# A change to a kernel

A Trainium2 kernel in Tile for eight cores. Each change is traced through the code before it is run; then its result is given, and at the end why.

## The inputs

From the reference program:

~~~python
kernel_name = 'mk_seq_preln_d2_jaxref_r8_156705'
~~~

The reference program's inputs, by name, type and shape, before any split over the cores:

~~~text
L0_attn_x: bfloat16 [2, 512, 512]
L0_attn_Wq: bfloat16 [512, 512]
L0_attn_Wk: bfloat16 [512, 128]
L0_attn_Wv: bfloat16 [512, 128]
L0_attn_Wo: bfloat16 [512, 512]
L0_ffn_w1q: bfloat16 [1376, 128]
L0_ffn_a1: bfloat16 [2, 512]
L0_ffn_b1: bfloat16 [1376, 2]
L0_ffn_w3q: bfloat16 [1376, 128]
L0_ffn_a3: bfloat16 [2, 512]
L0_ffn_b3: bfloat16 [1376, 2]
L0_ffn_w2q: bfloat16 [512, 344]
L0_ffn_a2: bfloat16 [2, 1376]
L0_ffn_b2: bfloat16 [512, 2]
L1_attn_wq: bfloat16 [512, 4096]
L1_attn_wk: bfloat16 [512, 1024]
L1_attn_wv: bfloat16 [512, 1024]
L1_attn_wo: bfloat16 [4096, 512]
L1_ffn_w_gate_up: bfloat16 [2752, 512]
L1_ffn_w_down: bfloat16 [512, 1376]
~~~

## The kernel

This version passes the check below.

~~~python
import numpy as np
import ml_dtypes
import concourse.bass as bass
from concourse import mybir
A = mybir.AluOpType
AF = mybir.ActivationFunctionType
BF = mybir.dt.bfloat16
F32 = mybir.dt.float32
NPBF = ml_dtypes.bfloat16
ALL8 = ("core_a", "core_b", "hbm")
GROUPS = [list(range(8))]
NEG = -1.0e30
EPS = 1e-5
QLEAD, WOLEAD = 9, 15.6
PREP0, PREP1 = 3, 3
KO = [0, 512, 896, 1152]
def input_shard_spec():
    return {
        "L0_attn_x": ("core_a", None, None),
        "L1_attn_wq": (None, ALL8),
        "L1_attn_wk": (None, ALL8),
        "L1_attn_wv": (None, ALL8),
        "L1_ffn_w_gate_up": (ALL8, None),
        "L1_ffn_w_down": (ALL8, None),
    }
def _tables():
    t = np.arange(512, dtype=np.float32)
    inv0 = (1.0 / 500000.0 ** (np.arange(0, 16, 2, dtype=np.float32) / 16)).astype(np.float32)
    f0 = t[:, None] * inv0[None, :]
    c0, s0 = np.cos(f0), np.sin(f0)
    rope0 = np.concatenate([c0, c0, s0, -s0], axis=1).astype(np.float32)
    HD = 128
    inv = 1.0 / 500000.0 ** (np.arange(0, HD, 2, dtype=np.float64) / HD)
    wl = 2.0 * np.pi / inv
    smooth = (1024 / wl - 1.0) / (4.0 - 1.0)
    sc = np.where(wl > 1024.0, inv / 8.0, inv)
    mid = (wl <= 1024.0) & (wl >= 256.0)
    sc = np.where(mid, (1 - smooth) * inv / 8.0 + smooth * inv, sc).astype(np.float32)
    f1 = sc[:, None] * t[None, :]
    cos1 = np.concatenate([np.cos(f1), np.cos(f1)], axis=0)
    sin1 = np.concatenate([np.sin(f1), -np.sin(f1)], axis=0)
    own = np.zeros((8, 128, 32), np.float32)
    msk = np.zeros((8, 128, 128), np.float32)
    for c in range(8):
        j = c % 4
        for i in range(4):
            for r in range(32):
                own[c, i * 32 + r] = rope0[i * 128 + 32 * j + r]
        for r in range(32):
            row = np.where(np.arange(128) > 32 * j + r, NEG, 0.0)
            for h in range(4):
                msk[c, h * 32 + r] = row
    mask1 = np.where(np.arange(128)[None, :] > np.arange(128)[:, None], NEG, 0.0)
    return dict(
        rope0=rope0,
        own=own.reshape(1024, 32),
        msk=msk.reshape(1024, 128).astype(NPBF),
        cs1=np.stack([cos1, sin1], axis=1).reshape(128, 1024).astype(NPBF),
        cst=np.concatenate([np.eye(128), np.kron(np.ones((4, 4)), np.eye(32)), mask1], axis=1).astype(NPBF),
    )
def kernel(tc, ins, outs):
    nc = tc.nc
    out = outs[0]
    T = _tables()
    d_rope0 = nc.inline_tensor(T["rope0"], name="rope0_tab")
    d_own = nc.inline_tensor(T["own"], name="own_tab")
    d_msk = nc.inline_tensor(T["msk"], name="msk_tab")
    d_cs1 = nc.inline_tensor(T["cs1"], name="cs1_tab")
    d_cst = nc.inline_tensor(T["cst"], name="cst_tab")
    x = ins["L0_attn_x"]
    from contextlib import ExitStack
    def after(inst, prev, why):
        tc.add_manual_dep(
            inst.ins, prev.ins.name,
            mybir.DependencyInfo(mybir.DependencyClass.Sync, mybir.DependencyReason.DATA), reason=why,
        )
    with ExitStack() as es:
        es.enter_context(nc.allow_low_precision(reason="bf16 operands, fp32 accumulation"))
        es.enter_context(nc.allow_non_contiguous_dma(reason="tiny lora factors"))
        P = es.enter_context(tc.sbuf_pool(name="persist", bufs=1))
        W = es.enter_context(tc.sbuf_pool(name="work", bufs=2))
        psA = es.enter_context(tc.psum_pool(name="psA", bufs=3))
        psB = es.enter_context(tc.psum_pool(name="psB", bufs=2))
        psC = es.enter_context(tc.psum_pool(name="psC", bufs=2))
        psP = es.enter_context(tc.psum_pool(name="psP", bufs=1))
        def pA():
            return psA.tile([128, 512], F32, name="pA")
        def pB():
            return psB.tile([128, 512], F32, name="pB")
        def pC():
            return psC.tile([128, 512], F32, name="pC")
        def pCb():
            return psC.tile([128, 1024], BF, name="pC")
        def pP():
            return psP.tile([128, 512], F32, name="pP")
        def pPb():
            return psP.tile([128, 1024], BF, name="pP")
        pid = nc.partition_id()
        xb = P.tile([128, 4, 512], BF, name="xb", tag="e0")
        xo = P.tile([128, 512], BF, name="xo")
        cst = P.tile([128, 384], BF, name="cst")
        ident, A32, mask1 = cst[:, 0:128], cst[:, 128:256], cst[:, 256:384]
        for i in range(4):
            eng = nc.sync if i % 2 == 0 else nc.scalar
            eng.dma_start(out=xb[:, i, :], in_=x[0, i * 128 : (i + 1) * 128, :])
        nc.scalar.dma_start(out=cst[:], in_=d_cst[:])
        wkv = P.tile([128, 4, 256], BF, name="wkv")
        nc.sync.dma_start(out=wkv[:, :, 0:128], in_=ins["L0_attn_Wk"].rearrange("(c p) d -> p c d", p=128))
        nc.scalar.dma_start(out=wkv[:, :, 128:256], in_=ins["L0_attn_Wv"].rearrange("(c p) d -> p c d", p=128))
        rope0 = P.tile([128, 4, 32], F32, name="rope0")
        nc.sync.dma_start(out=rope0[:], in_=d_rope0.rearrange("(i p) f -> p i f", p=128))
        wq0 = P.tile([128, 4, 512], BF, name="wq0", tag="e2")
        nc.sync.dma_start(out=wq0[:], in_=ins["L0_attn_Wq"].rearrange("(c p) d -> p c d", p=128))
        ropeo = P.tile([128, 32], F32, name="ropeo")
        mt0 = P.tile([128, 512], BF, name="mt0")
        maskB = mt0[:, 384:512]
        half = P.tile([128, 4], F32, name="half")
        mp = P.tile([128, 4, 4, 128], BF, name="mp", tag="hlb")
        Va = P.tile([128, 4, 8, 17], BF, name="Va")
        mt1 = P.tile([128, 512], BF, name="mt1")
        u4 = P.tile([128, 128], BF, name="u4")
        u2 = P.tile([128, 128], BF, name="u2")
        with tc.manual_schedule(engines={nc.gpsimd.engine}):
            nc.gpsimd.memset(half[:], -0.5)
            nc.gpsimd.memset(mp[:], 0.0)
            nc.gpsimd.memset(Va[:, :, :, 16:17], 1.0)
            nc.gpsimd.memset(mt0[:, 0:384], 0.0)
            nc.gpsimd.memset(u4[:], 0.0)
            nc.gpsimd.memset(u2[:], 0.0)
            nc.gpsimd.memset(mt1[:, 0:384], 0.0)
            nc.gpsimd.dma_start(out=ropeo[:], in_=d_own[bass.ds(pid * 128, 128), :])
            nc.gpsimd.dma_start(out=maskB, in_=d_msk[bass.ds(pid * 128, 128), :])
        wgu_s = P.tile([128, 3, 512], BF, name="wgu_s", tag="k3")
        wgu = ins["L1_ffn_w_gate_up"]
        nc.sync.dma_start(out=wgu_s[:, 0:2, :], in_=wgu[0:256, :].rearrange("(t p) d -> p t d", p=128))
        nc.sync.dma_start(out=wgu_s[0:88, 2, :], in_=wgu[256:344, :])
        wd_s = P.tile([64, 1376], BF, name="wd_s", tag="k4")
        nc.sync.dma_start(out=wd_s[:], in_=ins["L1_ffn_w_down"][:, :])
        w13 = P.tile([128, 2, 11, 128], BF, name="w13", tag="e5")
        for g, nm in enumerate(("L0_ffn_w1q", "L0_ffn_w3q")):
            nc.sync.dma_start(out=w13[:, g, 0:10, :], in_=ins[nm][0:1280, :].rearrange("(t p) d -> p t d", p=128))
            nc.sync.dma_start(out=w13[0:96, g, 10, :], in_=ins[nm][1280:1376, :])
        w2s = P.tile([128, 4, 344], BF, name="w2s")
        nc.sync.dma_start(out=w2s[:], in_=ins["L0_ffn_w2q"].rearrange("(t p) f -> p t f", p=128))
        offs = nc.sync.snap((nc.sync.partition_id() % 4) * 32)
        for i in range(4):
            nc.sync.dma_start(out=xo[32 * i : 32 * i + 32, :], in_=x[0, bass.ds(offs + i * 128, 32), :])
        wo0 = P.tile([128, 4, 512], BF, name="wo0", tag="e3")
        wo0v = ins["L0_attn_Wo"].rearrange("(k h d) n -> k h d n", k=8, h=4)
        for k in range(8):
            nc.sync.dma_start(out=wo0[16 * k : 16 * k + 16, :, :], in_=wo0v[k].rearrange("h d n -> d h n"))
        a13 = P.tile([4, 512], BF, name="a13")
        for g, (na, nb) in enumerate((("L0_ffn_a1", "L0_ffn_b1"), ("L0_ffn_a3", "L0_ffn_b3"))):
            nc.sync.dma_start(out=a13[2 * g : 2 * g + 2, :], in_=ins[na][:, :])
        a2s = P.tile([2, 1376], BF, name="a2s")
        b2t = P.tile([128, 512], BF, name="b2t")
        nc.vector.memset(b2t[:], 0.0)
        nc.sync.dma_start(out=a2s[:], in_=ins["L0_ffn_a2"][:, :])
        nc.sync.dma_start(out=b2t[0:2, :], in_=ins["L0_ffn_b2"].rearrange("f c -> c f"))
        wq1 = P.tile([128, 4, 512], BF, name="wq1")
        nc.sync.dma_start(out=wq1[:], in_=ins["L1_attn_wq"].rearrange("(c p) d -> p c d", p=128))
        wkv1 = P.tile([128, 4, 256], BF, name="wkv1")
        nc.sync.dma_start(out=wkv1[:, :, 0:128], in_=ins["L1_attn_wk"].rearrange("(c p) d -> p c d", p=128))
        nc.sync.dma_start(out=wkv1[:, :, 128:256], in_=ins["L1_attn_wv"].rearrange("(c p) d -> p c d", p=128))
        cs1 = P.tile([128, 2, 512], BF, name="cs1")
        nc.sync.dma_start(out=cs1[:], in_=d_cs1.rearrange("p (c t) -> p c t", c=2))
        wo1t = P.tile([128, 32, 512], BF, name="wo1t")
        wov = ins["L1_attn_wo"].rearrange("(h p) n -> p h n", p=128)
        def wo1(hd):
            return wo1t[:, hd, :]
        zt = P.tile([128, 512], BF, name="zt", tag="e4")
        nc.vector.memset(zt[:], 0.0)
        Kp = P.tile([128, 4, 8, 32], BF, name="Kp", tag="k0")
        nc.vector.memset(Kp[:], 0.0)
        nc.vector.memset(Kp[:, :, :, 16:17], -1.0)
        Qp = P.tile([128, 2, 4, 4, 32], BF, name="Qp", tag="k1")
        nc.vector.memset(Qp[:], 0.0)
        Va1 = P.tile([128, 2, 4, 128], BF, name="Va1")
        def layernorm(src, dst):
            st = W.tile([128, 6], F32, name="st", bufs=4)
            mv = W.tile([128, 2], F32, name="mv", bufs=4)
            rs = W.tile([128, 1], F32, name="rs", bufs=4)
            nc.vector.bn_stats(out=st[:], in_=src)
            nc.vector.bn_aggr(out=mv[:], in_=st[:])
            nc.vector.tensor_scalar(rs[:], mv[:, 1:2], EPS, None, op0=A.add)
            nc.gpsimd.tensor_tensor(rs[:], rs[:], half[:, 0:1], op=A.pow)
            nc.vector.tensor_scalar(dst, src, mv[:, 0:1], rs[:], op0=A.subtract, op1=A.mult)
        def transpose4(src, dst, eng):
            pt = pCb()
            for c in range(4):
                nc.tensor.transpose(pt[:, c * 128 : (c + 1) * 128], src[:, c * 128 : (c + 1) * 128], ident)
            pv = pt[:, 0:512].rearrange("p (c t) -> p c t", c=4)
            if eng == "v":
                nc.vector.tensor_copy(dst, pv)
            else:
                nc.scalar.copy(dst, pv)
        def warm(n, lhsT, rhs):
            wf = psP.tile([128, 512], F32, name="pP")
            for _ in range(n):
                nc.tensor.matmul(wf[:], lhsT=lhsT, rhs=rhs, start=True, stop=True)
        warm(18, zt[:, 0:128], zt[:])
        xT = P.tile([128, 4, 512], BF, name="xT", tag="e1")
        xoT = P.tile([128, 4, 128], BF, name="xoT")
        KTt = P.tile([128, 2, 512], BF, name="KTt", tag="hla")
        KT = [KTt[:, g, :] for g in range(2)]
        QTz = P.tile([128, 2, 4, 512], BF, name="QTz", tag="qz")
        for q in range(4):
            nc.scalar.copy(QTz[:, 0, q], zt[:])
        mv0 = P.tile([128, 4, 2], F32, name="mv0")
        rs0 = P.tile([128, 4], F32, name="rs0")
        for i2 in range(2):
            for i in (2 * i2, 2 * i2 + 1):
                st = W.tile([128, 6], F32, name="st", bufs=4)
                nc.vector.bn_stats(out=st[:], in_=xb[:, i, :])
                nc.vector.bn_aggr(out=mv0[:, i, :], in_=st[:])
            i = 2 * i2
            nc.vector.tensor_scalar(rs0[:, i : i + 2], mv0[:, i : i + 2, 1], EPS, None, op0=A.add)
            pw_i = nc.gpsimd.tensor_tensor(rs0[:, i : i + 2], rs0[:, i : i + 2], half[:, 0:2], op=A.pow)
        for q in range(4):
            late = nc.gpsimd.memset(QTz[:, 1, q], 0.0)
            after(late, pw_i, "behind the first layernorm")
        for i2 in range(2):
            kv = pA()
            for ii in range(2):
                i = 2 * i2 + ii
                xn = W.tile([128, 512], BF, name="xn", tag="xn", bufs=5)
                nc.vector.tensor_scalar(xn[:], xb[:, i, :], mv0[:, i, 0:1], rs0[:, i : i + 1], op0=A.subtract, op1=A.mult)
                transpose4(xn, xT[:, :, i * 128 : (i + 1) * 128], "s" if ii == 0 else "v")
                for c in range(4):
                    nc.tensor.matmul(kv[:, ii * 256 : ii * 256 + 256], lhsT=xT[:, c, i * 128 : (i + 1) * 128], rhs=wkv[:, c, :], start=(c == 0), stop=(c == 3))
            kvv = kv[:].rearrange("p (i v k d) -> p i v k d", i=2, v=2, k=8)
            t1 = W.tile([128, 512], F32, name="rt1", tag="f32", bufs=4)
            t2 = W.tile([128, 512], F32, name="rt2", tag="f32", bufs=4)
            t1v = t1[:, 0:256].rearrange("p (i k d) -> p i k d", i=2, k=8)
            t2v = t2[:, 0:256].rearrange("p (i k d) -> p i k d", i=2, k=8)
            tab = rope0[:, 2 * i2 : 2 * i2 + 2, :]
            nc.vector.tensor_tensor(t1v, kvv[:, :, 0], tab[:, :, 0:16].unsqueeze(2).to_broadcast([128, 2, 8, 16]), op=A.mult)
            nc.vector.tensor_tensor(t2v, kvv[:, :, 0], tab[:, :, 16:32].unsqueeze(2).to_broadcast([128, 2, 8, 16]), op=A.mult)
            kd = Kp[:, 2 * i2 : 2 * i2 + 2]
            nc.gpsimd.tensor_tensor(kd[..., 0:8], t1v[..., 0:8], t2v[..., 8:16], op=A.add)
            nc.gpsimd.tensor_tensor(kd[..., 8:16], t1v[..., 8:16], t2v[..., 0:8], op=A.add)
            nc.scalar.copy(Va[:, 2 * i2 : 2 * i2 + 2, :, 0:16], kvv[:, :, 1])
        jv = nc.vector.snap((nc.vector.partition_id() % 4) * 32)
        for c in range(4):
            xo_i = nc.vector.tensor_copy(
                xoT[:, c, :].rearrange("p (i r) -> p i r", i=4),
                xT[:, c, :].rearrange("p (i t) -> p i t", i=4)[:, :, bass.ds(jv, 32)],
            )
        qps = pA()
        for c in range(4):
            nc.tensor.matmul(qps[:], lhsT=xoT[:, c, :], rhs=wq0[:, c, :], start=(c == 0), stop=(c == 3))
        qv = qps[:].rearrange("p (n d) -> p n d", n=32)
        t1 = W.tile([128, 512], F32, name="rt1", tag="f32", bufs=4)
        t2 = W.tile([128, 512], F32, name="rt2", tag="f32", bufs=4)
        t1v = t1[:].rearrange("p (n d) -> p n d", n=32)
        t2v = t2[:].rearrange("p (n d) -> p n d", n=32)
        nc.vector.tensor_tensor(t1v, qv, ropeo[:, 0:16].unsqueeze(1).to_broadcast([128, 32, 16]), op=A.mult)
        nc.vector.tensor_tensor(t2v, qv, ropeo[:, 16:32].unsqueeze(1).to_broadcast([128, 32, 16]), op=A.mult)
        for g in range(2):
            qd = Qp[:, g].rearrange("p h s d -> p s h d")
            w1 = t1v[:, 16 * g : 16 * g + 16, :].rearrange("p (s h) d -> p s h d", h=4)
            w2 = t2v[:, 16 * g : 16 * g + 16, :].rearrange("p (s h) d -> p s h d", h=4)
            eng = nc.vector if g == 0 else nc.gpsimd
            eng.tensor_tensor(qd[..., 0:8], w1[..., 0:8], w2[..., 8:16], op=A.add)
            q_add = eng.tensor_tensor(qd[..., 8:16], w1[..., 8:16], w2[..., 0:8], op=A.add)
        b13 = P.tile([128, 2, 1376], BF, name="b13", tag="e0")
        late = nc.gpsimd.memset(b13[:], 0.0)
        after(late, q_add, "behind the rotary adds")
        for g, nb in enumerate(("L0_ffn_b1", "L0_ffn_b3")):
            nc.sync.dma_start(out=b13[2 * g : 2 * g + 2, g, :], in_=ins[nb].rearrange("f c -> c f"))
        nc.gpsimd.tensor_copy(mt1[:, 384:512], mask1)
        for g in range(2):
            pt = pCb()
            for i in range(4):
                nc.tensor.transpose(pt[:, i * 128 : (i + 1) * 128], Kp[:, i, 4 * g : 4 * g + 4, :], ident)
            nc.scalar.copy(KT[g], pt[:, 0:512])
            pq = pCb()
            for h in range(4):
                nc.tensor.transpose(pq[:, h * 128 : (h + 1) * 128], Qp[:, g, h, :, :], ident)
            for q in range(4):
                rows = slice(32 * q, 32 * q + 32)
                dst = QTz[rows, g, q, :].rearrange("p (i h r) -> p h i r", i=4, h=4)
                src = pq[rows, 0:512].rearrange("p (h i r) -> p h i r", h=4, i=4)
                if q % 2 == 0:
                    qt_ev = nc.vector.tensor_copy(dst, src)
                    q_ev = qt_ev if g == 0 else q_ev
                else:
                    nc.scalar.copy(dst, src)
        for i in range(4):
            warm(2, ident, xT[:, :, i * 128 : i * 128 + 128])
        def gather(dst, src, pattern):
            with tc.collective(replica_groups=GROUPS, shared_outs=[dst], sems=1) as cc:
                (recv,) = cc.sems
                n = cc.remote_dma_broadcast_einops(dst, src, remote_sem=recv, repeat=pattern)
                cc.wait_inc(recv, n, acquire=[dst])
        cn = P.tile([128, 4, 8, 16], BF, name="cn")
        steps = []
        def at(key, fn):
            steps.append((key, len(steps), fn))
        sps, pms, cps, PTs = {}, {}, {}, {}
        FP = [(3, 0), (0, 0), (3, 1), (0, 1), (2, 0), (1, 0), (2, 1), (1, 1)]
        SP = [(kt, q) for kt in range(4) for q in range(2)]
        def emit_s(p, k):
            i, qq = FP[k]
            sp = sps[p, k] = pA()
            nc.tensor.matmul(sp[:, 0 : (i + 1) * 128], lhsT=QTz[:, p // 2, 2 * (p % 2) + qq, i * 128 : i * 128 + 128], rhs=KT[p // 2][:, 0 : (i + 1) * 128], start=True, stop=True)
        def emit_max(p, k):
            i, qq = FP[k]
            N, q = (i + 1) * 128, 2 * (p % 2) + qq
            scr = W.tile([128, 512], BF, name="scr", tag="qb", bufs=3)
            nc.vector.tensor_tensor_reduce(
                out=scr[:, 0:N], in0=sps[p, k][:, 0:N], in1=mt0[:, 512 - N : 512], scale=1.0, scalar=-3.0e38,
                op0=A.add, op1=A.max, accum_out=mp[:, p, i, 32 * q + 16 : 32 * q + 17],
            )
        def emit_mt(p, i):
            if i == 3:
                pms[p] = pCb()
            nc.tensor.transpose(pms[p][:, i * 128 : (i + 1) * 128], mp[:, p, i, :], ident)
        def emit_add(p):
            for q in (2 * (p % 2), 2 * (p % 2) + 1):
                rows = slice(32 * q, 32 * q + 32)
                nc.vector.tensor_tensor(QTz[rows, p // 2, q, :], QTz[rows, p // 2, q, :], pms[p][rows, 0:512], op=A.add)
        def emit_exp(p, k):
            kt, qq = SP[k]
            N, q, g = 512 - 128 * kt, 2 * (p % 2) + qq, p // 2
            if kt == 0:
                PTs[p, qq] = W.tile([128, 1280], BF, name="PT0", tag="PT", bufs=4)
            st = pA() if p == 3 and k % 2 else pB()
            nc.tensor.matmul(st[:, 0:N], lhsT=KT[g][:, kt * 128 : (kt + 1) * 128], rhs=QTz[:, g, q, kt * 128 : 512], start=True, stop=False)
            nc.tensor.matmul(st[:, 0:128], lhsT=mt0[:, 384:512], rhs=ident, start=False, stop=True)
            nc.scalar.activation(PTs[p, qq][:, KO[kt] : KO[kt] + N], st[:, 0:N], AF.Exp, scale=0.25)
        def emit_av(p, qq):
            if qq == 0:
                cps[p] = pC()
            for i in range(4):
                o = (qq * 4 + i) * 17
                for kt in range(i + 1):
                    nc.tensor.matmul(cps[p][:, o : o + 17], lhsT=PTs[p, qq][:, KO[kt] + (i - kt) * 128 : KO[kt] + (i - kt + 1) * 128],
                                     rhs=Va[:, kt, 2 * p + qq, :], start=(kt == 0), stop=(kt == i))
        def emit_norm(p):
            cpv = cps[p][:, 0:136].rearrange("p (s i d) -> p s i d", s=2, i=4)
            rec = W.tile([128, 2, 4, 1], F32, name="rec0")
            nc.vector.reciprocal(rec[:], cpv[:, :, :, 16:17])
            for qq in range(2):
                nc.vector.tensor_tensor(cn[:, :, 2 * p + qq, :], cpv[:, qq, :, 0:16], rec[:, qq, :, :].to_broadcast([128, 4, 16]), op=A.mult)
        for p in range(4):
            for k in range(8):
                at(8 * p + k - 2.5, lambda p=p, k=k: emit_s(p, k))
                at(8 * p + k, lambda p=p, k=k: emit_max(p, k))
                last = p == 3
                at(8 * p + 10 + k + 0.1, lambda p=p, k=k: emit_exp(p, k))
            for i, k in ((3, 2), (0, 3), (2, 6), (1, 7)):
                at(8 * p + k + 0.7, lambda p=p, i=i: emit_mt(p, i))
            at(8 * p + 9.2, lambda p=p: emit_add(p))
            at(8 * p + 19.2, lambda p=p: emit_av(p, 0))
            at(8 * p + 19.7, lambda p=p: emit_av(p, 1))
            at(8 * p + 21.2, lambda p=p: emit_norm(p))
        pre1 = P.tile([128, 4, 344], BF, name="pre1")
        pre1d = P.tile([128, 11, 64], BF, name="pre1d")
        nc.gpsimd.memset(pre1d[:, 10, :], 0.0)
        Wgu1t = P.tile([128, 4, 2784], BF, name="Wgu1")
        Wgu1 = Wgu1t
        nc.gpsimd.memset(Wgu1t[:, :, 2752:2784], 0.0)
        Wd1 = P.tile([128, 11, 512], BF, name="Wd1")
        def prep_gu(c2):
            pw = pPb()
            for cc in range(2):
                c = c2 * 2 + cc
                for t, M in enumerate((128, 128, 88)):
                    o = cc * 344 + t * 128
                    nc.tensor.transpose(pw[:, o : o + M], wgu_s[0:M, t, c * 128 : (c + 1) * 128], ident[0:M, 0:M])
            nc.scalar.copy(pre1[:, 2 * c2 : 2 * c2 + 2, :], pw[:, 0:688].rearrange("p (c f) -> p c f", c=2))
        def prep_d():
            pw = pPb()
            for it in range(11):
                M = min(128, 1376 - it * 128)
                nc.tensor.transpose(pw[0:M, it * 64 : it * 64 + 64], wd_s[:, it * 128 : it * 128 + M], ident[0:64, 0:64])
            nc.scalar.mul(pre1d[:, 0:10, :], pw[:, 0:640].rearrange("p (c f) -> p c f", f=64), 0.5)
            nc.scalar.mul(pre1d[0:96, 10, :], pw[0:96, 640:704], 0.5)
        w1T = P.tile([128, 2, 1376], BF, name="w1T")
        w2T = P.tile([128, 3, 512], BF, name="w2T")
        aT = P.tile([128, 4, 4], BF, name="aT")
        a2T = P.tile([128, 4, 3, 2], BF, name="a2T")
        def prep_w1(g, lo, hi):
            pw = pPb()
            for it in range(lo, hi):
                M = min(128, 1376 - it * 128)
                nc.tensor.transpose(pw[:, (it - lo) * 128 : (it - lo) * 128 + M], w13[0:M, g, it, :], ident[0:M, 0:M])
            n = min(hi * 128, 1376) - lo * 128
            nc.scalar.copy(w1T[:, g, lo * 128 : lo * 128 + n], pw[:, 0:n])
        def prep_w2(t):
            M = (128, 128, 88)[t]
            pw = pPb()
            for k in range(4):
                nc.tensor.transpose(pw[0:M, k * 128 : k * 128 + 128], w2s[:, k, t * 128 : t * 128 + M], ident)
            nc.scalar.mul(w2T[0:M, t, :], pw[0:M, 0:512], 0.5)
        def prep_a():
            pw = pPb()
            for c in range(4):
                nc.tensor.transpose(pw[:, 4 * c : 4 * c + 4], a13[:, c * 128 : c * 128 + 128], ident[0:4, 0:4])
            for q in range(4):
                for t, M in enumerate((128, 128, 88)):
                    o = 16 + (q * 3 + t) * 2
                    nc.tensor.transpose(pw[0:M, o : o + 2], a2s[:, q * 344 + t * 128 : q * 344 + t * 128 + M], ident[0:2, 0:2])
            nc.scalar.copy(aT[:], pw[:, 0:16].rearrange("p (c f) -> p c f", c=4))
            a2v = pw[:, 16:40].rearrange("p (q t f) -> p q t f", q=4, t=3)
            nc.scalar.copy(a2T[:, :, 0:2, :], a2v[:, :, 0:2, :])
            nc.scalar.copy(a2T[0:88, :, 2, :], a2v[0:88, :, 2, :])
        preps = [lambda: prep_gu(0), lambda: prep_gu(1), prep_d]
        for g in range(2):
            for lo, hi in ((0, 6), (6, 11)):
                preps.append(lambda g=g, lo=lo, hi=hi: prep_w1(g, lo, hi))
        preps += [lambda: prep_w2(0), lambda: prep_w2(1), lambda: prep_w2(2), prep_a]
        for k in range(5):
            at(k + 0.3, lambda: warm(1, ident, xT[:, :, 0:128]))
        for n, fn in enumerate(preps):
            at(PREP0 + PREP1 * n + 0.4, fn)
        with tc.manual_schedule(engines={nc.tensor.engine, nc.vector.engine}):
            for _, _, fn in sorted(steps, key=lambda x: x[:2]):
                fn()
        with tc.collective(replica_groups=GROUPS, shared_outs=[Wgu1[:, :, 0:2752], Wd1[:]], sems=2) as cc:
            r1, r2 = cc.sems
            n1 = cc.remote_dma_broadcast_einops(Wgu1[:, :, 0:2752], pre1[:], remote_sem=r1, repeat="R p c f -> S p c (R f)")
            n2 = cc.remote_dma_broadcast_einops(Wd1[:], pre1d[:], remote_sem=r2, repeat="R p c f -> S p c (R f)")
            cc.wait_inc(r1, n1, acquire=[Wgu1[:, :, 0:2752]])
            cc.wait_inc(r2, n2, acquire=[Wd1[:]])
        nc.sync.dma_start(out=wo1t[:, 0:16, :], in_=wov[:, 0:16, :])
        nc.sync.dma_start(out=wo1t[:, 16:32, :], in_=wov[:, 16:32, :])
        pt = pCb()
        for i in range(4):
            nc.tensor.transpose(pt[:, i * 128 : (i + 1) * 128], cn[:, i, :, :], ident)
        cT = P.tile([128, 4, 4, 32], BF, name="cT")
        nc.vector.tensor_copy(cT[:].rearrange("p h i r -> p i h r"), pt[:, 0:512].rearrange("p (i h r) -> p i h r", i=4, h=4))
        op = pC()
        nc.tensor.matmul(op[:], lhsT=ident, rhs=xo[:], start=True, stop=False)
        for h in range(4):
            nc.tensor.matmul(op[:], lhsT=cT[:, h, :, :], rhs=wo0[:, h, :], start=False, stop=(h == 3))
        warm(4, wo0[:, 0, 0:128], cT[:])
        def norm_and_split(ps, nm, tag):
            st = W.tile([128, 6], F32, name="st", bufs=4)
            mv = W.tile([128, 2], F32, name="mv", bufs=4)
            rs = W.tile([128, 1], F32, name="rs", bufs=4)
            nc.vector.bn_stats(out=st[:], in_=ps[:])
            xs_ = W.tile([128, 512], F32, name="xf32", tag="f32", bufs=4)
            nc.scalar.copy(xs_[:], ps[:])
            nc.vector.bn_aggr(out=mv[:], in_=st[:])
            nc.vector.tensor_scalar(rs[:], mv[:, 1:2], EPS, None, op0=A.add)
            pw = nc.gpsimd.tensor_tensor(rs[:], rs[:], half[:, 0:1], op=A.pow)
            xn = W.tile([128, 512], BF, name="xn", tag="xn", bufs=5)
            nc.vector.tensor_scalar(xn[:], xs_[:], mv[:, 0:1], rs[:], op0=A.subtract, op1=A.mult)
            hl = P.tile([128, 2, 512], BF, name=nm, tag=tag)
            hi = nc.gpsimd.tensor_copy(hl[:, 0, :], xs_[:])
            after(hi, pw, "behind the rstd on the same engine")
            nc.gpsimd.tensor_tensor(hl[:, 1, :], xs_[:], hl[:, 0, :], op=A.subtract)
            return xn, hl
        xn, hl1 = norm_and_split(op, "hl1", "hla")
        pt = pCb()
        for c in range(4):
            nc.tensor.transpose(pt[:, c * 128 : (c + 1) * 128], xn[:, c * 128 : (c + 1) * 128], ident)
        xnT = W.tile([128, 4, 128], BF, name="fxT", bufs=1)
        nc.vector.tensor_copy(xnT[:], pt[:, 0:512].rearrange("p (c t) -> p c t", c=4))
        px = pC()
        for c in range(4):
            nc.tensor.matmul(px[:, 0:128], lhsT=xn[:, c * 128 : (c + 1) * 128], rhs=ident, start=(c == 0), stop=(c == 3))
        xsT = P.tile([128, 128], BF, name="xsT")
        nc.scalar.copy(xsT[:], px[:, 0:128])
        pu = pC()
        for c in range(4):
            nc.tensor.matmul(pu[0:4, 0:128], lhsT=aT[:, c, :], rhs=xnT[:, c, :], start=(c == 0), stop=(c == 3))
        nc.scalar.mul(u4[0:4, :], pu[0:4, 0:128], 0.5)
        yp = pP()
        nc.tensor.matmul(yp[:], lhsT=ident, rhs=hl1[:, 0, :], start=True, stop=False)
        nc.tensor.matmul(yp[:], lhsT=ident, rhs=hl1[:, 1, :], start=False, stop=False)
        h0 = P.tile([128, 3, 4, 128], BF, name="h0", tag="k3")
        hs = P.tile([128, 3, 128], BF, name="hs")
        def swiglu(gp, up, dst, M, n):
            th = W.tile([128, 512], BF, name="th", tag="qb", bufs=3)
            nc.scalar.activation(th[0:M, 0:n], gp[0:M, 0:n], AF.Tanh, scale=0.5)
            ub = W.tile([128, 512], BF, name="ub", tag="qt1", bufs=3)
            nc.scalar.copy(ub[0:M, 0:n], up[0:M, 0:n])
            tg = W.tile([128, 512], BF, name="tg", tag="qt2", bufs=3)
            nc.vector.scalar_tensor_tensor(tg[0:M, 0:n], th[0:M, 0:n], 1.0, gp[0:M, 0:n], op0=A.add, op1=A.mult)
            nc.vector.tensor_tensor(dst, tg[0:M, 0:n], ub[0:M, 0:n], op=A.mult)
        for t, M in enumerate((128, 128, 88)):
            gp, up = pA(), pB()
            for g, ps in ((0, gp), (1, up)):
                for q in range(4):
                    o = q * 344 + t * 128
                    nc.tensor.matmul(ps[0:M, q * 128 : q * 128 + 128], lhsT=w1T[:, g, o : o + M], rhs=xsT[:], start=True, stop=False)
                    nc.tensor.matmul(ps[0:M, q * 128 : q * 128 + 128], lhsT=b13[:, g, o : o + M], rhs=u4[:], start=False, stop=True)
            swiglu(gp, up, h0[0:M, t].rearrange("p q n -> p (q n)"), M, 512)
            ht = W.tile([128, 2, 128], BF, name="ht")
            nc.vector.tensor_tensor(ht[0:M], h0[0:M, t, 0:2, :], h0[0:M, t, 2:4, :], op=A.add)
            nc.vector.tensor_tensor(hs[0:M, t, :], ht[0:M, 0, :], ht[0:M, 1, :], op=A.add)
        pu = pC()
        for t, M in enumerate((128, 128, 88)):
            for q in range(4):
                nc.tensor.matmul(pu[0:2, 0:128], lhsT=a2T[0:M, q, t, :], rhs=h0[0:M, t, q, :], start=(t == 0 and q == 0), stop=(t == 2 and q == 3))
        nc.scalar.mul(u2[0:2, :], pu[0:2, 0:128], 0.25)
        for t, M in enumerate((128, 128, 88)):
            nc.tensor.matmul(yp[:], lhsT=hs[0:M, t, :], rhs=w2T[0:M, t, :], start=False, stop=False)
        nc.tensor.matmul(yp[:], lhsT=u2[:], rhs=b2t[:], start=False, stop=True)
        xn, hl2 = norm_and_split(yp, "hl2", "hlb")
        xs = P.tile([128, 4, 128], BF, name="xs")
        transpose4(xn, xs[:], "v")
        xg = P.tile([128, 16, 8, 32], BF, name="xg", tag="xgfin")
        xsv = xs[:].rearrange("p c (i r) -> p (c i) r", r=32)
        with tc.collective(replica_groups=GROUPS, shared_outs=[xg[:]], sems=1) as cc:
            n = cc.remote_dma_broadcast_einops(xg[:, 0:8], xsv[:, 0:8], remote_sem=cc.sems[0], repeat="R p f r -> S p f R r")
            n += cc.remote_dma_broadcast_einops(xg[:, 8:16], xsv[:, 8:16], remote_sem=cc.sems[0], repeat="R p f r -> S p f R r")
            cc.wait_inc(cc.sems[0], n, acquire=[xg[:]])
        wf = pC()
        for _ in range(16):
            nc.tensor.matmul(wf[:, 0:256], lhsT=wo0[:, 0, 0:128], rhs=hs[:, 0:2, :], start=True, stop=True)
        KT1 = P.tile([128, 2, 512], BF, name="KT1", tag="k0")
        QT1q = P.tile([128, 4, 2, 512], BF, name="QT1q", tag="qz")
        QT1 = [QT1q[:, h] for h in range(4)]
        def xview(b, c):
            return xg[:, 4 * c : 4 * c + 4, 4 * b : 4 * b + 4, :]
        sendt = [P.tile([128, 2, 8, 128], BF, name="send01", tag="e0"), P.tile([128, 2, 8, 128], BF, name="send23", tag="e1")]
        recvt = [P.tile([128, 2, 8, 128], BF, name="recv01", tag="e3"), P.tile([128, 2, 8, 128], BF, name="recv23", tag="e5")]
        send = [sendt[h // 2][:, h % 2] for h in range(4)]
        recv = [recvt[h // 2][:, h % 2] for h in range(4)]
        SC1 = float(1.0 / np.sqrt(128.0))
        wop = pP()
        steps = []
        pss, qbs, t1s, sps, nms, lss, sms, pes, pts, rcs, rbs, cps, PTs = ({} for _ in range(13))
        def proj(key, tag, wsl, b, dst, pool, mul=None, add=None):
            mul, add = mul or nc.gpsimd, add or nc.gpsimd
            def mm(c0):
                if c0 == 0:
                    pss[tag] = pool()
                for c in (c0, c0 + 1):
                    nc.tensor.matmul(pss[tag][:], lhsT=wsl(c), rhs=xview(b, c), start=(c == 0), stop=(c == 3))
            def evac():
                qb = W.tile([128, 512], BF, name="qb", tag="qb", bufs=3)
                nc.scalar.copy(qb[:], pss[tag][:])
                t1 = W.tile([128, 512], BF, name="qt1", tag="qt1", bufs=3)
                mul.tensor_tensor(t1[:], qb[:], cs1[:, 0, :], op=A.mult)
                qbs[tag], t1s[tag] = qb, t1
            def rot():
                qb = qbs[tag]
                t2 = W.tile([128, 512], BF, name="qt2", tag="qt2", bufs=3)
                nc.vector.tensor_tensor(t2[0:64, :], qb[64:128, :], cs1[64:128, 1, :], op=A.mult)
                nc.vector.tensor_tensor(t2[64:128, :], qb[0:64, :], cs1[0:64, 1, :], op=A.mult)
                add.tensor_tensor(dst, t1s[tag][:], t2[:], op=A.add)
            at(key, lambda: mm(0))
            at(key + 0.5, lambda: mm(2))
            at(key + 1.1, evac)
            at(key + 1.8, rot)
        def v_proj(b):
            vp = pB()
            for i in range(4):
                for c in range(4):
                    nc.tensor.matmul(vp[:, i * 128 : (i + 1) * 128], lhsT=xg[:, 4 * c + i, 4 * b : 4 * b + 4, :].rearrange("p R r -> p (R r)"), rhs=wkv1[:, c, 128:256], start=(c == 0), stop=(c == 3))
            nc.scalar.copy(Va1[:, b], vp[:].rearrange("p (i d) -> p i d", i=4))
        def wo_mm(h, c):
            if h == 0 and c == 0:
                nc.tensor.matmul(wop[:], lhsT=ident, rhs=hl2[:, 0, :], start=True, stop=False)
                nc.tensor.matmul(wop[:], lhsT=ident, rhs=hl2[:, 1, :], start=False, stop=False)
            nc.tensor.matmul(wop[:], lhsT=recv[h][:, c, :], rhs=wo1(4 * c + h), start=False, stop=(h == 3 and c == 7))
        def l1_s(u, k):
            h, b, qt = u // 2, u % 2, QO[k]
            N = (qt + 1) * 128
            sps[u, k] = pA()
            nc.tensor.matmul(sps[u, k][:, 0:N], lhsT=QT1[h][:, b, qt * 128 : (qt + 1) * 128], rhs=KT1[:, b, 0:N], start=True, stop=True)
        def l1_max(u, k):
            qt = QO[k]
            N = (qt + 1) * 128
            if k == 0:
                nms[u] = W.tile([128, 4], F32, name="nm", bufs=3)
                lss[u] = W.tile([128, 4], F32, name="ls", bufs=3)
            sm = sms[u, k] = W.tile([128, 512], F32, name="sm", tag="f32", bufs=4)
            nc.vector.tensor_tensor_reduce(
                out=sm[:, 0:N], in0=sps[u, k][:, 0:N], in1=mt1[:, 512 - N : 512], scale=-SC1, scalar=3.0e38,
                op0=A.add, op1=A.min, accum_out=nms[u][:, qt : qt + 1],
            )
        def l1_exp(u, k):
            qt = QO[k]
            N = (qt + 1) * 128
            pe = pes[u, k] = W.tile([128, 512], BF, name="pe", tag="xn", bufs=5)
            nc.scalar.activation(pe[:, 0:N], sms[u, k][:, 0:N], AF.Exp, scale=-1.0, bias=nms[u][:, qt : qt + 1], accum_out=lss[u][:, qt : qt + 1])
        def l1_t(u, k):
            qt = QO[k]
            pt = pts[u, k] = psB.tile([128, 1024], BF, name="pB")
            for kt in range(qt + 1):
                nc.tensor.transpose(pt[:, kt * 128 : kt * 128 + 128], pes[u, k][:, kt * 128 : kt * 128 + 128], ident)
        def l1_pt(u, k):
            qt = QO[k]
            if k == 0:
                PTs[u] = W.tile([128, 4, 512], BF, name="PT1", tag="PT", bufs=4)
            dst = PTs[u][:, 0 : qt + 1, qt * 128 : qt * 128 + 128]
            src = pts[u, k][:, 0 : (qt + 1) * 128].rearrange("p (k q) -> p k q", q=128)
            if qt in (0, 1):
                nc.vector.tensor_copy(dst, src)
            else:
                nc.scalar.copy(dst, src)
        def l1_rc(u):
            rcs[u] = W.tile([128, 4], BF, name="rc")
            nc.vector.reciprocal(rcs[u][:], lss[u][:])
        def l1_rb(u):
            rb = pCb()
            for qt in range(4):
                nc.tensor.transpose(rb[:, qt * 128 : qt * 128 + 128], rcs[u][:, qt : qt + 1].to_broadcast([128, 128]), ident)
            rbs[u] = W.tile([128, 512], BF, name="rbs", tag="rbs", bufs=2)
            nc.vector.tensor_copy(rbs[u][:], rb[:, 0:512])
        def l1_av(u):
            cps[u] = pC()
            for kt in range(4):
                nc.tensor.matmul(cps[u][:, kt * 128 : 512], lhsT=Va1[:, u % 2, kt, :], rhs=PTs[u][:, kt, kt * 128 : 512], start=(kt == 0), stop=(kt == 3))
        def l1_norm(u):
            h, b = u // 2, u % 2
            nc.vector.tensor_tensor(
                send[h][:, 4 * b : 4 * b + 4, :].rearrange("p j (i r) -> p i j r", i=4),
                cps[u][:].rearrange("p (i j r) -> p i j r", i=4, j=4),
                rbs[u][:].rearrange("p (i j r) -> p i j r", i=4, j=4),
                op=A.mult,
            )
            if b == 1:
                n = cc.remote_dma_broadcast_einops(recv[h], send[h], remote_sem=cc.sems[h], rearrange="R p S f -> S p R f")
                cc.wait_inc(cc.sems[h], n, acquire=[recv[h]])
        QO = (3, 0, 2, 1)
        wk = lambda c: wkv1[:, c, 0:128]
        wq = lambda h: (lambda c: wq1[:, c, h * 128 : (h + 1) * 128])
        proj(-20.0, "k0", wk, 0, KT1[:, 0, :], pA, nc.vector, nc.vector)
        proj(-19.0, "q0", wq(0), 0, QT1[0][:, 0, :], pA, None, nc.vector)
        proj(-18.0, "k1", wk, 1, KT1[:, 1, :], pA, nc.vector, nc.vector)
        proj(-17.0, "q1", wq(0), 1, QT1[0][:, 1, :], pC, None, nc.vector)
        at(-15.95, lambda: v_proj(0))
        proj(-15.0, "q2", wq(1), 0, QT1[1][:, 0, :], pC)
        at(-13.9, lambda: v_proj(1))
        for u in range(3, 8):
            proj(4 * u - QLEAD, f"q{u}", wq(u // 2), u % 2, QT1[u // 2][:, u % 2, :], pC)
        for u in range(8):
            for k in range(4):
                at(4 * u + k - 2.5, lambda u=u, k=k: l1_s(u, k))
                at(4 * u + k, lambda u=u, k=k: l1_max(u, k))
                at(4 * u + k + 0.4, lambda u=u, k=k: l1_exp(u, k))
                at(4 * u + k + 2.2, lambda u=u, k=k: l1_t(u, k))
                at(4 * u + k + 2.7, lambda u=u, k=k: l1_pt(u, k))
            at(4 * u + 4.8, lambda u=u: l1_rc(u))
            at(4 * u + 5.4, lambda u=u: l1_rb(u))
            at(4 * u + 6.4, lambda u=u: l1_av(u))
            at(4 * u + 7.3, lambda u=u: l1_norm(u))
        for h in range(3):
            for c in range(8):
                at(8 * h + WOLEAD + 0.5 * c, lambda h=h, c=c: wo_mm(h, c))
        with tc.collective(replica_groups=GROUPS, shared_outs=recv, sems=4) as cc:
            with tc.manual_schedule(engines={nc.tensor.engine, nc.vector.engine, nc.scalar.engine}):
                for _, _, fn in sorted(steps, key=lambda x: x[:2]):
                    fn()
                wf = pC()
                for _ in range(4):
                    nc.tensor.matmul(wf[:], lhsT=ident, rhs=send[3][:, 4:8, :], start=True, stop=True)
                for c in range(8):
                    wo_mm(3, c)
                for _ in range(10):
                    nc.tensor.matmul(wf[:], lhsT=ident, rhs=send[3][:, 4:8, :], start=True, stop=True)
        xn, hl3 = norm_and_split(wop, "hl3", "hla")
        xnT = W.tile([128, 4, 128], BF, name="fxT", bufs=1)
        transpose4(xn, xnT[:], "v")
        yps = [pP(), pC()]
        hT = P.tile([128, 11, 128], BF, name="hT", tag="k4")
        for b0, nt in ((0, 4), (4, 4), (8, 3)):
            gp, up = pA(), pB()
            for (ps, g) in ((gp, 0), (up, 1)):
                for k in range(nt):
                    o = g * 1376 + (b0 + k) * 128
                    for c in range(4):
                        nc.tensor.matmul(ps[:, k * 128 : k * 128 + 128], lhsT=Wgu1[:, c, o : o + 128], rhs=xnT[:, c, :], start=(c == 0), stop=(c == 3))
            swiglu(gp, up, hT[:, b0 : b0 + nt, :].rearrange("p a t -> p (a t)"), 128, nt * 128)
        fint = P.tile([128, 2, 8, 256], BF, name="fin", tag="xgfin")
        fin = [fint[:, i] for i in range(2)]
        xf = [P.tile([128, 256], BF, name=f"xf{i}") for i in range(2)]
        outv = out[:, :, :].rearrange("b (i j r) d -> i r b j d", i=4, j=4)
        with tc.collective(replica_groups=GROUPS, shared_outs=fin, sems=2) as cc:
            for i in range(2):
                yp = yps[i]
                sl = slice(256 * i, 256 * i + 256)
                nc.tensor.matmul(yp[:, 0:256], lhsT=ident, rhs=hl3[:, 0, sl], start=True, stop=False)
                nc.tensor.matmul(yp[:, 0:256], lhsT=ident, rhs=hl3[:, 1, sl], start=False, stop=False)
                for it in range(11):
                    M = min(128, 1376 - it * 128)
                    nc.tensor.matmul(yp[:, 0:256], lhsT=hT[0:M, it, :], rhs=Wd1[0:M, it, sl], start=False, stop=(it == 10))
                nc.vector.tensor_copy(xf[i][:], yp[:, 0:256])
                n = cc.remote_dma_broadcast_einops(fin[i], xf[i][:], remote_sem=cc.sems[i], repeat="R p f -> S p R f")
                cc.wait_inc(cc.sems[i], n, acquire=[fin[i]])
        for i in range(2):
            for k in range(8):
                q, b = k // 2, k % 2
                eng = (nc.sync, nc.scalar, nc.gpsimd)[k % 3]
                eng.dma_start(out=outv[q, :, b, :, 256 * i : 256 * i + 256], in_=fin[i][32 * q : 32 * q + 32, 4 * b : 4 * b + 4, :])
~~~

## The check

Each version is built for the chip and then run in the instruction-level simulator with its race detector on. The run must end, and the outputs must be finite and agree with the reference within bounds. A version can fail by a data race, a semaphore race, a deadlock, NaN or inf, wrong values, a read of memory that it has not written, or a refusal by the build. The simulator fills memory that was never written with NaN and refuses most reads of bytes that still belong to an earlier tile. Tile gives a tile its slot at its first write; tiles of one tag take their slots in the order in which the code first writes them, while other ready work may be reordered; a deadlock over slots is found when the kernel is built.

## Change 1, to the kernel above

~~~diff
--- before.py
+++ after.py
@@ -638,10 +638,10 @@
                 at(4 * u + k + 0.4, lambda u=u, k=k: l1_exp(u, k))
                 at(4 * u + k + 2.2, lambda u=u, k=k: l1_t(u, k))
                 at(4 * u + k + 2.7, lambda u=u, k=k: l1_pt(u, k))
-            at(4 * u + 4.8, lambda u=u: l1_rc(u))
-            at(4 * u + 5.4, lambda u=u: l1_rb(u))
+            at(4 * u + 5.6, lambda u=u: l1_rc(u))
+            at(4 * u + 7.15, lambda u=u: l1_rb(u))
             at(4 * u + 6.4, lambda u=u: l1_av(u))
-            at(4 * u + 7.3, lambda u=u: l1_norm(u))
+            at(4 * u + 7.6, lambda u=u: l1_norm(u))
         for h in range(3):
             for c in range(8):
                 at(8 * h + WOLEAD + 0.5 * c, lambda h=h, c=c: wo_mm(h, c))
~~~

### Trace

1. The single hunk moves three keys in the `steps` list of the second attention layer.
 - `l1_rc` goes from 4u+4.8 to 4u+5.6. It touches `rcs[u]` (tag rc) and `lss[u]` (tag ls).
 - `l1_rb` goes from 4u+5.4 to 4u+7.15. It touches a `psC` tile through `pCb()`, and `rbs[u]`.
 - `l1_norm` goes from 4u+7.3 to 4u+7.6. It touches `cps[u]`, `rbs[u]`, `send` and the remote broadcast.
 - `l1_av` stays at 4u+6.4 and is now issued before `l1_rb`.

2. `l1_rc`: does the later reciprocal hold a `ls` slot too long? `lss[u]` is created at key 4u, and its last `accum_out` write is `l1_exp(u,3)` at 4u+3.4. The read is now at 4u+5.6. The tiles of u and u+1 (4u+4) overlap; u+2 starts at 4u+8. Two are live against `bufs=3`. `rcs[u]` lives from 4u+5.6 to 4u+7.15, and the next one starts at 4u+9.6, so that fits `bufs=2`. This closes.

3. Data order inside one unit: `rc` 5.6, `av` 6.4, `rb` 7.15, `norm` 7.6 for u=0. `rcs[0]` is written before the transposes read it, and `rbs[0]` is written by `nc.vector.tensor_copy(rbs[u][:], rb[:, 0:512])` before `l1_norm` reads it. No reader comes before its writer, so values and unwritten reads are not at issue.

4. `l1_norm` against its consumers: `norm(1)` now falls at 11.6, while `wo_mm(0,0)` falls at 15.6; for h=2, `norm(5)` is at 27.6 and `wo_mm(2,0)` at 31.6. For h=3 the `wo_mm` calls come after the whole list, whose last norm is at 35.6. The order holds.

5. PSUM slots: `psC` has `bufs=2`, and `pC()` and `pCb()` both use `name="pC"`, so one tag with two slots of 2 KiB serves every such tile. Its users inside the list are the projections given `pC` (q1 to q7), `l1_rb` and `l1_av`. A projection holds its tile from `mm(0)` at key, through `mm(2)` at key+0.5, to `nc.scalar.copy(qb[:], pss[tag][:])` at key+1.1.

6. First trips: q1 holds a slot from -17 to -15.9, q2 from -15 to -13.9, and q3 (key 12-9=3) from 3 to 4.1. No `rb` or `av` tile exists then, so all are served.

7. Around u=0, with q4 at key 16-9=7, the sorted order touching `psC` is:
 - 6.4 `l1_av(0)`: PE writes `cps[0]`, first slot.
 - 7.0 q4 `mm(0)`: PE writes c=0,1, second slot.
 - 7.15 `l1_rb(0)`: PE transposes into a third tile.
 - 7.5 q4 `mm(2)`: PE writes c=2,3.
 - 7.6 `l1_norm(0)`: DVE reads `cps[0]` and `rbs[0]`.
 - 8.1 q4 `evac`: ACT reads the projection.

8. Could a slot be freed before 7.15 all the same? The `cps[0]` slot is released only after `l1_norm(0)`, which reads `rbs[u][:]`. That tile is filled by the copy from `rb`, which needs the transposes at 7.15. So this release waits on the tile that asks for it.

9. Could the q4 slot be freed instead? Its release needs `evac`, which reads the sum finished by `mm(2)`. `mm(2)` is on PE at 7.5, behind `l1_rb(0)`. The list runs under `tc.manual_schedule(engines={nc.tensor.engine, nc.vector.engine, nc.scalar.engine})`, so PE keeps the written order and `mm(2)` cannot pass the blocked transposes. The Trainium skill's TensorE page lets only LDWEIGHTS be pulled ahead, with matmuls kept in program order. Both releases depend on `l1_rb(0)`.

10. Comparison with the old keys: `rb(0)` at 5.4 was copied out by its own DVE step before `av` at 6.4 and q4 at 7.0, leaving two live tiles. The present count of three results from the move.

11. A middle trip, u=2: `av` 14.4, q6 `mm(0)` 15.0, `rb` 15.15, `mm(2)` 15.5, `norm` 15.6 gives the same cycle. The last trip, u=7: `av` 34.4, `rb` 35.15, `norm` 35.6 has no projection beside it and would fit.

12. Forecast: the first fault met is the slot cycle at `l1_rb(0)`, independent of timing because every release sits behind the blocked transposes. Capacity is unchanged and no operand is new, so a slot deadlock found when the kernel is built is expected.

Verdict before the run: it deadlocks (chance of passing: 3 in 100).

### Result

The version deadlocked.

~~~text
concourse.bass_interp.DeadlockException: Deadlock detected!
Tile pC_1325 (needed by I-1326, InstMatmult from kernel.py::604) is waiting for a slot of tag 'pC' (without tag= or offset=, a tile's tag is its name) of pool 'psC' (bufs=2); all of that tag's slots are held by pC_1309, pC_1320.
If the tiles on a line above must be live at the same time, raise bufs= for their tag or give some of them another tag.
Core 0, ins I-1327, InstMatmult from kernel.py::604 deadlocked waiting for instruction I-1326, InstMatmult from kernel.py::604 to start in instruction I-1327
Core 0, ins I-1328, InstMatmult from kernel.py::604 deadlocked waiting for instruction I-1326, InstMatmult from kernel.py::604 to start in instruction I-1328
Core 0, ins I-1331, InstTensorCopy from kernel.py::606 deadlocked waiting for instruction I-1328, InstMatmult from kernel.py::604 to complete in instruction I-1331
Core 0, ins I-1331, InstTensorCopy from kernel.py::606 deadlocked waiting for instruction I-1327, InstMatmult from kernel.py::604 to complete in instruction I-1331
Core 0, ins I-1331, InstTensorCopy from kernel.py::606 deadlocked waiting for instruction I-1326, InstMatmult 
~~~

## Trying a fix

Steps 7 to 9 found this fault. I-1326 is the first transpose of `l1_rb`, asking for pC_1325; pC_1309 and pC_1320 are likely `cps[0]` and q4's tile. The cut message ends there. `l1_rb` must be issued before q4's `mm(0)` at 7.0, yet stay behind `l1_av`.

~~~diff
--- before.py
+++ after.py
@@ -640,5 +640,5 @@
                 at(4 * u + k + 2.7, lambda u=u, k=k: l1_pt(u, k))
             at(4 * u + 5.6, lambda u=u: l1_rc(u))
-            at(4 * u + 7.15, lambda u=u: l1_rb(u))
+            at(4 * u + 6.95, lambda u=u: l1_rb(u))
             at(4 * u + 6.4, lambda u=u: l1_av(u))
             at(4 * u + 7.6, lambda u=u: l1_norm(u))
~~~

At 4u+6.4 `l1_av` takes one slot and at 4u+6.95 `l1_rb` the other. Its DVE copy is issued in the same step and needs only those transposes and `rcs[u]`, so it frees the slot that the projection at 4u+7 asks for. `l1_norm` at 4u+7.6 then frees the other before the next `l1_av`. The new risk is PE waiting on that copy, but no earlier DVE step needs later PE work. The moved keys of `l1_rc` and `l1_norm` stay. Chance of passing: 95 in 100.

The patched version passed the check.

The pass confirms that two `psC` slots suffice with `l1_rb` at 4u+6.95; the patched version was not run on a chip. It cures the fault and gives up only 0.2 of the key's delay. "must be issued before" is too strong: with `l1_rb` and then `l1_norm` moved past q4's `evac` at 8.1, q4's slot would be free for the transposes, untried. "yet stay behind `l1_av`" keeps the change's order; the cure does not need it.

## Why change 1 failed

The deciding rule is that a tag has at most as many live tiles as `bufs`, and a manually ordered engine does not pass an instruction that waits for a slot. The code and the message show the two slots of `pC`. Before the change, `l1_rb` at 4u+5.4 had its copy out issued before `l1_av` and the next projection each took a slot, so two tiles were enough.

On a chip. The build stops while the instructions are being ordered, so no program exists and nothing reaches a chip.

The trace in hindsight. The forecast was right, and steps 7 to 9 decided it. The message confirms three tiles of `pC` for two slots, with the waiting one belonging to the transposes. The cycle recurs for u=0 to 3, since only q4 to q7 begin between an `l1_av` and its `l1_rb`. The failing build stopped at 7.15, before a third `ls` tile, a second `rc` tile or any `wo_mm`, so it tested none of the orders in steps 2 to 4. The patched version keeps the moved `l1_rc` and `l1_norm` and passed, which bears those orders out with `l1_rb` at 4u+6.95.

To carry over. When a key in a hand-ordered list moves, list every tile of the same tag that is first written between the new position and its old one or is still held there, and check that some holder can be released without the instruction now waiting for a slot.
